# A change to a kernel

A Trainium2 kernel in raw Bass. Each change is traced through the code before it is run; then its result is given, and at the end why.

## The inputs

From the reference program:

~~~python
kernel_name = 'mk_cond_seq_d2_seqx_r4_9d95fd'
~~~

The reference program's inputs, by name, type and shape:

~~~text
x: float32 [8, 512, 256]
cond_1024: float32 [8, 256]
mask_BxS_bf1: bool [8, 512]
mask_BxS_bk0: bool [8, 512]
L0_cond_torus_dist: float32 [1, 512, 512]
L0_cond_ln1_g: float32 [256]
L0_cond_ln1_b: float32 [256]
L0_cond_Wqkv: float32 [256, 768]
L0_cond_Wout: float32 [256, 256]
L0_cond_torus_scale: float32 [16]
L0_cond_ln2_g: float32 [256]
L0_cond_ln2_b: float32 [256]
L0_cond_W1: float32 [256, 1024]
L0_cond_b1: float32 [1024]
L0_cond_W2: float32 [1024, 256]
L0_cond_b2: float32 [256]
L0_cond_Wt: float32 [256, 512]
L0_cond_bt: float32 [512]
L1_cond_qkv_w: float32 [256, 768]
L1_cond_proj_w: float32 [256, 256]
L1_cond_proj_b: float32 [256]
L1_cond_fc1_w: float32 [256, 1024]
L1_cond_fc1_b: float32 [1024]
L1_cond_fc2_w: float32 [1024, 256]
L1_cond_fc2_b: float32 [256]
L1_cond_ada1_w: float32 [256, 256]
L1_cond_ada1_b: float32 [256]
L1_cond_ada2_w: float32 [256, 1536]
L1_cond_ada2_b: float32 [1536]
~~~

## The kernel

This version passes the check below. Parts that the changes do not touch are left out, as marked.

~~~python
from contextlib import ExitStack
import concourse.bass as bass
from concourse import mybir
ALU = mybir.AluOpType
ACT = mybir.ActivationFunctionType
F32 = mybir.dt.float32
F32R = mybir.dt.float32r
U8 = mybir.dt.uint8
I32 = mybir.dt.int32
P = 128
EPS = 1e-5
PAD = 1e30
QUERY_SCALE = (-0.25, 0.25)
def build(nc, d, out):
    B, L, D = d["x"].shape
    H = d["L0_cond_torus_scale"].shape[0]
    F = d["L0_cond_W1"].shape[1]
    HD = D // H
    TT = L // P
    DC = D // P
    FCH = F // P
    HG = 4
    G = H // HG
    SLOT = P // HG
    TERMS = ((0, 0), (0, 1), (1, 0))
    HROWS = len(TERMS) * HD
    MASK_AT = 2 * HROWS
    KROWS = MASK_AT + 1
    UNITS = 2 * H
    HALF = L // 2
# ... lines 31 to 33 left out
    EARLY = L - P
    PEAK_AT = KROWS
    ALL_ROWS = KROWS + 4
    ROWS_LOADED = 4 * 16
    STORED = 2 * len(TERMS) * 16
    N = 2 * B
    DENSE = 3
    assert HD == 16 and TT == 4 and DC == 2 and G == 4 and FCH == 8
    FIRST = {0: [("v", 0)], 1: [("v", 1)], 2: [("t3", 0), ("t3", 1)], 4: [("v", 2)], 5: [("v", 3), ("t1", 0)],
             6: [("t1", 1)], 7: [("wout", 0)], 8: [("wout", 1)], 9: [("wout", 2)], 10: [("wout", 3)],
             11: [("qk", 0)], 12: [("qk", 1)], 13: [("qk", 2)], 14: [("qk", 3)], 15: [("t2", 0), ("t2", 1)],
             17: [("up", 0), ("up", 1), ("up", 2), ("up", 3)], 21: [("up", 4), ("up", 5), ("up", 6), ("up", 7)],
             27: [("down", 0)], 30: [("down", 1)], 32: [("down", 2)], 35: [("down", 3)]}
    STEPS = UNITS + 5
    FIRST_DOWN = {25: (0, 2), 26: (2, 5), 27: (5, 8), 28: (8, 12), 29: (12, 14), 30: (14, 17), 31: (17, 20),
# ... lines 49 to 59 left out
    ANY = {0: [("v", 0), ("v", 1)], 1: [("t3", 0), ("t3", 1)], 2: [("v", 2), ("v", 3)], 3: [("t1", 0), ("t1", 1)],
# ... lines 61 to 64 left out
    ANY_DOWN = {25 + n: (4 * n, 4 * n + 4) for n in range(FCH)}
    ANY_NORM = {2: ("norm", 1), 8: ("stats", 0), 10: ("norm", 0)}
    ATTEND = 7
    OUT = 8
    TOKENS = 9
# ... lines 70 to 83 stand in the diff
        for n in range(N):
            order += listed(FIRST if n < B else second, n)
# ... lines 86 to 92 left out
    with ExitStack() as ctx:
        def sb(name, shape, dt=F32):
            return ctx.enter_context(nc.sbuf_tensor(name, shape, dt))
# ... lines 96 to 99 left out
        def dram(name, shape, dt=F32):
            return nc.dram_tensor(name, shape, dt, kind="Internal").ap()
        x_mid = dram("x_mid", (B, L, D))
        qk_rows = dram("qk_rows", (N, 2, H, HROWS, L))
        mod_rows = dram("mod_rows", (B, 4 * D))
        flags = dram("flags", (1, 1), I32)
        score = ctx.enter_context(nc.psum_tensor("score", [P, 2, L], F32))
        score_bank = [score[:, i, :] for i in range(2)]
        pair_scores = score[:, :, :].rearrange("p a b -> p (a b)").rearrange("p (t a k) -> p t a k", t=TT, a=2)
        turned_bank = [ps(f"turned{i}") for i in range(2)]
        pv_bank = ps("pv")
        token_bank = pv_bank[:, HALF:L]
        dense_bank = [ps(f"dense{i}") for i in range(DENSE)]
        w_qkv = sb("w_qkv", [P, 2, DC, 3 * D], F32R)
        w_out = sb("w_out", [P, 2, DC, D], F32R)
        w_up = sb("w_up", [P, 2, DC, F], F32R)
        w_down = sb("w_down", [P, FCH, D])
        up_bias = sb("up_bias", [P, FCH])
        down_bias = sb("down_bias", [P, D])
        out_bias = sb("out_bias", [P, D])
        ident = sb("ident", [P, P])
# ... lines 121 to 128 stand in the diff
            return shifted[:, i, :, :].rearrange("p a (c n) -> p (a c) n", n=D)
        x_in_t = sb("x_in_t", [P, TT, D])
        x_res = sb("x_res", [P, TT, D])
# ... lines 132 to 139 left out
        qk_high = sb("qk_high", [P, 4, L], F32R)
        qk_low = sb("qk_low", [P, 4, L], F32R)
        q_rows = sb("q_rows", [ALL_ROWS, G, HG // 2, L], F32R)
        k_rows = sb("k_rows", [ALL_ROWS, 2, HG // 2, 2, L], F32R)
        v_ext = sb("v_ext", [P, TT, H, SLOT])
        bias = sb("bias", [P, 2, 2, L])
# ... lines 146 to 152 left out
        hidden = sb("hidden", [P, FCH, L])
# ... lines 154 to 164 left out
        mask_neg = sb("mask_neg", [1, L], F32R)
        mask_col = sb("mask_col", [P, TT], U8)
        mask_colf = sb("mask_colf", [P, TT])
# ... lines 168 to 176 stand in the diff
        early_any = sb("early_any", [1, 1])
        early_flag = sb("early_flag", [1, 1], I32)
        cond_t = sb("cond_t", [P, DC, B])
# ... lines 180 to 193 stand in the diff
                 "early_ready", "early_turned", "flag_step", "flag_ready", "mod_stored", "flag_stored",
                 "x_loaded", "res_loaded", "mask_loaded", "mask_ready", "col_loaded", "col_ready", "vmask_ready",
                 "mod_loaded", "halves_stored0", "halves_stored1", "base_free", "group0_loaded", "group1_loaded", "few0_loaded", "few1_loaded", "few2_loaded", "few3_loaded",
# ... lines 197 to 224 left out
        def used(piece, n):
            return s[f"dense_used{place(piece, n) % DENSE}"]
# ... lines 227 to 231 left out
        def piece_read(eng, piece, n):
            eng.wait_ge(s[f"dense_used{place(piece, n) % DENSE}"], place(piece, n) // DENSE + 1)
        def piece_ready(eng, piece, n):
            eng.wait_ge(s["dense_ready"], place(piece, n) + 1)
        def halves_ready(eng, name, n):
            if n < B and name != "t3":
                eng.wait_ge(s[name + "_low"], DC * n + DC)
            else:
                for c in range(DC):
# ... lines 241 to 258 stand in the diff
        @block.sync
        def _(sp):
            def load_x(m):
                if m >= B:
                    sp.wait_ge(s["y_stored"], 16 * (m - B + 1))
                src = d["x"][m] if m < B else x_mid[m - B]
                sp.dma_start(x_in_t[:, :, :], src.rearrange("(t p) n -> p t n", p=P)).then_inc(s["x_loaded"], 16)
# ... lines 266 to 276 left out
            def load_mask(m):
                rows = d["mask_BxS_bf1"] if m < B else d["mask_BxS_bk0"]
                sp.dma_start(mask_row[:, :], rows[m % B:m % B + 1, :]).then_inc(s["mask_loaded"], 16)
                if m >= B:
                    with nc.allow_non_contiguous_dma(reason="the mask laid on partitions"):
                        sp.dma_start(mask_col[:, :], rows[m - B].rearrange("(t p) -> p t", p=P))\
                            .then_inc(s["col_loaded"], 16)
            def store_half(m, c):
                piece_read(sp, ("qk", c), m)
                heads = slice(H // 2 * (c // 2), H // 2 * (c // 2) + H // 2)
                for r, term in enumerate(TERMS):
                    src = (qk_high, qk_low)[term[c % 2]]
                    sp.dma_start(qk_rows[m, c % 2, heads, HD * r:HD * r + HD, :], src[:, c, :].bitcast(F32))\
                        .then_inc(s[f"halves_stored{c // 2}"], 16)
            def load_few(m, g):
# ... lines 292 to 297 left out
                sp.dma_start(q_rows[0:MASK_AT, g, :, :].bitcast(F32),
                             qk_rows[m, 0, heads, :, :].rearrange("(h a) r n -> (a r) h n", a=2)).then_inc(loaded, 16)
                for a in range(2):
                    sp.dma_start(k_rows[HROWS * a:HROWS * a + HROWS, g % 2, :, a, key_slot(g)].bitcast(F32),
                                 qk_rows[m, 1, heads, :, L - P:L].rearrange("(h a) r n -> a r h n", a=2)[a])\
                        .then_inc(loaded, 16)
# ... lines 304 to 310 stand in the diff
                if m > 0 or g > 1:
                    sp.wait_ge(s["scores_ready"], TILES * m + TILES // G * (g - 1))
                loaded = s[f"group{g % 2}_loaded"]
                heads = slice(HG * g, HG * (g + 1))
                sp.dma_start(q_rows[0:MASK_AT, g % 2, :, :].bitcast(F32),
                             qk_rows[m, 0, heads, :, :].rearrange("(h a) r n -> (a r) h n", a=2)).then_inc(loaded, 16)
                for a in range(2):
                    sp.dma_start(k_rows[HROWS * a:HROWS * a + HROWS, g % 2, :, a, :].bitcast(F32),
                                 qk_rows[m, 1, heads, :, :].rearrange("(h a) r n -> a r h n", a=2)[a])\
                        .then_inc(loaded, 16)
                sp.dma_start(k_rows[MASK_AT:KROWS, g % 2, :, :, :].rearrange("p h a n -> p (h a) n").bitcast(F32),
                             mask_neg[:, :].bitcast(F32).unsqueeze(1).broadcast_to([1, HG, L])).then_inc(loaded, 16)
# ... lines 323 to 331 left out
            def store_y(m):
# ... lines 333 to 342 left out
                dst = x_mid[m] if m < B else out[m - B]
# ... lines 344 to 395 stand in the diff
                if n == B:
# ... lines 397 to 423 left out
                if n == B:
                    store_y(B - 1)
                    piece_read(sp, ("up", FCH - 1), B - 1)
                    piece_read(sp, ("up", FCH - 2), B - 1)
# ... lines 428 to 434 stand in the diff
            def turn(n):
# ... lines 436 to 440 left out
                if n > 0:
                    if n > 1:
                        sp.wait_ge(s["y_ready"], n - 1)
                    if n == 1:
                        sp.wait_ge(s["mod_stored"], 16)
# ... lines 446 to 462 left out
                if n < B:
                    load_group(n, 3)
# ... lines 465 to 470 stand in the diff
                    load_group(n + 1, 1)
# ... lines 472 to 481 left out
                if n == B:
                    store_y(B - 1)
                    piece_read(sp, ("up", FCH - 1), B - 1)
                    piece_read(sp, ("up", FCH - 2), B - 1)
# ... lines 486 to 492 stand in the diff
                    load_res(N - 1)
# ... lines 494 to 498 left out
        def _(pool):
# ... lines 500 to 530 left out
            def mask(m):
                pool.wait_ge(s["mask_loaded"], 16 * m + 16)
                pad = -PAD if m < B else PAD
                pool.tensor_scalar(mask_neg[:, :], mask_row[:, :], pad, -pad,
                                   ALU.mult, ALU.add).then_inc(s["mask_ready"], 1)
                pool.wait_ge(s["mask_ready"], m + 1)
            def value_mask(m):
# ... lines 538 to 541 left out
                pool.tensor_copy(v_ext[:, :, :, HD], mask_colf[:, :].unsqueeze(2).broadcast_to([P, TT, H]))\
# ... lines 543 to 548 stand in the diff
                    pool.wait_ge(s["res_loaded"], 16 * m + 16)
# ... lines 550 to 556 left out
            def prologue():
                pool.memset(ident[:, :], 0.0).then_inc(s["pool_consts"], 1)
                pool.memset(minus_half[:, :], -0.5).then_inc(s["pool_consts"], 1)
                pool.wait_ge(s["pool_consts"], 1)
# ... lines 561 to 574 stand in the diff
                    for t in range(TT):
# ... lines 576 to 612 left out
            def turn(n):
                if short(n):
                    short_turn(n)
                    return
                if n < B:
                    make_bias(n, 0)
                    make_bias(n, 1)
                    for k in range(UNITS):
                        subtract_max(n, k)
                        if k + 2 < UNITS and not bias_by_act(k + 2):
                            make_bias(n, k + 2)
                        if k == 2 and n + 1 < B:
                            inverse_std(n + 1, 0)
                        if k == 11 and n > 0:
                            inverse_std(n - 1, 1)
                        if k in ADD_BIAS and n > 0:
                            add_bias(n - 1, ADD_BIAS[k])
                        if k == 18:
                            pool.wait_ge(s["bias_ready"], 24 * n + k + 3 - (k + 3) // 4)
                            mask(n + 1)
                    if n + 1 == B:
                        value_mask(B)
                    return
                back(n - 1)
                if n + 1 < N:
                    mask(n + 1)
                    value_mask(n + 1)
                if n > B:
                    inverse_std(n - 1, 1)
# ... lines 642 to 653 left out
        def _(pe):
# ... lines 655 to 661 left out
            def transposes(bank, src, c):
                for t in range(TT):
                    mm = pe.transpose(bank[:, P * t:P * t + P], src[:, t, P * c:P * c + P], ident[:, :])
                return mm
            def down_chunks(m, first, last):
                for i, c in (divmod(x, FCH) for x in range(first, last)):
                    piece = ("down", i)
# ... lines 669 to 675 stand in the diff
                                   w_down[:, c, :], start=(c == 0), stop=(c == FCH - 1))
                    if c == FCH - 1:
                        mm.then_inc(s["dense_ready"], 1)
            def dense(piece, m):
# ... lines 680 to 682 left out
                bank = bank_of(piece, m)
# ... lines 684 to 690 stand in the diff
                        pe.wait_ge(s["x_loaded"], 16 * m + 16)
                elif name == "qk" and i == 0:
# ... lines 693 to 696 left out
                elif name == "wout" and i == 0:
                    pe.wait_ge(s["out_split"], part)
# ... lines 699 to 704 left out
                elif name == "up" and i == 0:
# ... lines 706 to 712 stand in the diff
                    mm = products(bank[:, :], [(halves(w_qkv, c, slice(col, col + P)), halves(feat_a, c, every))
                                               for c in range(DC)])
                elif name == "v":
                    mm = products(bank[:, 0:D], [(halves(feat_a, c, tokens), halves(w_qkv, c, slice(2 * D, 3 * D)))
# ... lines 717 to 806 left out
            def attend_heads(n, g):
# ... lines 808 to 810 left out
                pe.wait_ge(s["probs_ready"], TILES * n + TT * HG * (g + 1))
# ... lines 812 to 816 left out
                mm.then_inc(s["probs_used"], 2)
            def heads_to_tokens(n, g):
                pe.wait_ge(s["head_out_ready"], GQ * n + 2 * g + 2)
                for t in range(TT):
# ... lines 821 to 854 stand in the diff
                        attended = p >= 5 and p % 2 == 1
                        if 2 <= p < 2 + H // 2:
# ... lines 857 to 898 left out
        def _(act):
            def take_high(wide, raw, loaded, high, part):
                act.wait_ge(s[loaded], 16 * part)
                act.activation(wide[:, 0, :, :], raw, ACT.Copy).then_inc(s[high], 1)
            def take_qkv_high(c):
                act.wait_ge(s["wqkv_loaded"], 48)
# ... lines 905 to 911 stand in the diff
                if name in ("t1", "t2", "t3"):
                    high = (feat_a if name == "t1" else feat_m)[:, 0, i, :]
                    if m < B and name != "t3":
                        if name == "t1":
                            if m == 0 and i == 0:
# ... lines 917 to 923 stand in the diff
                        act.activation(high, feat_tmp[:, i, :], ACT.Copy).then_inc(s[name + "_high"], 1)
                    else:
                        act.activation(high, bank[:, :], ACT.Copy).then_inc(s[name + "_high"], 1)
                elif name == "qk":
# ... lines 928 to 930 left out
                    act.activation(qk_high[:, i, :], bank[:, :], ACT.Copy,
                                   scale=QUERY_SCALE[m // B] if i % 2 == 0 else 1.0).then_inc(s["qk_high"], 1)
                elif name == "v":
# ... lines 934 to 937 left out
                    act.activation(v_ext[:, i, :, 0:HD], bank[:, 0:D].rearrange("p (h e) -> p h e", h=H),
                                   ACT.Copy, scale=1.0 if m < B else mask_colf[:, i:i + 1])\
# ... lines 940 to 946 stand in the diff
                h = HG * (u // 8) + u % 4
# ... lines 948 to 950 left out
                act.activation(bias[:, u % 2, :, :], dist[:, 2 * half:2 * half + 2, :], ACT.Copy,
                               scale=scale[:, h:h + 1]).then_inc(s["act_bias_ready"], 1)
            def exps(n, u):
                if u == 0 and n > 0:
                    act.wait_ge(s["probs_used"], GQ * n)
                elif u >= RING and (u - RING) % HG == 0:
                    act.wait_ge(s["probs_used"], GQ * n + (u - RING) // HG + 1)
# ... lines 958 to 981 left out
            def normalize(m):
                act.wait_ge(s["norm_shift_ready"], m - B + 1)
                act.wait_ge(s["y_stored"], 16 * m)
                for t in range(TT):
                    ins = act.activation(x_norm[:, t, :], branches[1][:, t, :], ACT.Identity,
                                         scale=rstd[:, 1, t:t + 1], bias=norm_shift[:, t:t + 1])
                ins.then_inc(s["normed"], 1)
            def take_heads_out(n, g):
                act.wait_ge(s["probs_used"], GQ * n + 2 * g + 2)
# ... lines 991 to 1009 stand in the diff
                if short(n):
# ... lines 1011 to 1030 left out
                for k in range(STEPS):
# ... lines 1032 to 1036 left out
                        exps(n, k - 1)
                    if n < B and k + 2 < UNITS and bias_by_act(k + 2):
# ... lines 1039 to 1044 stand in the diff
                for gq in range(GQ):
                    if OUT + 4 * gq >= STEPS:
# ... lines 1047 to 1056 left out
        def _(dve):
            def take_low(wide, raw, high, split, part):
                dve.wait_ge(s[high], part)
                dve.tensor_tensor(wide[:, 1, :, :], raw, wide[:, 0, :, :].bitcast(F32), ALU.subtract)\
                    .then_inc(s[split], 1)
# ... lines 1062 to 1124 left out
            def first_norm(what, i, m):
                if i == 0 and what == "stats":
                    dve.wait_ge(s["x_loaded"], 16 * m + 16)
                    norm_stats(m, 0, x_in_t)
                elif i == 0:
                    if m > 2:
                        dve.wait_ge(s["y_stored"], 16 * (m - 2))
                    norm_apply(m, 0, x_in_t)
                elif what == "stats":
                    last_tiles_read("wout", m)
                    norm_stats(m, 1, x_res)
                else:
                    if m + 2 < B:
                        piece_ready(dve, ("t1", DC - 1), m + 2)
                    else:
                        dve.wait_ge(s["y_stored"], 16 * m)
                    norm_apply(m, 1, x_res)
            def second_norm(what, i, m, tiles=range(TT)):
                if what == "stats":
                    last_tiles_read(("wout", "down")[i], m)
# ... lines 1145 to 1169 left out
            def dense(piece, m):
                name, i = piece
                bank = bank_of(piece, m)
                if name in ("t1", "t2", "t3"):
# ... lines 1174 to 1178 left out
                    else:
                        dve.tensor_tensor(feat[:, 1, i, :], bank[:, :], feat[:, 0, i, :].bitcast(F32),
                                          ALU.subtract).then_inc(used(piece, m), 1)
                elif name == "qk":
                    dve.wait_ge(s["qk_high"], 4 * m + i + 1)
                    dve.scalar_tensor_tensor(out=qk_low[:, i, :], in0=bank[:, :],
# ... lines 1185 to 1194 stand in the diff
                        tile_stats(piece, m, 0)
                elif name == "down":
# ... lines 1197 to 1203 stand in the diff
                    dst, other = (x_norm, x_res[:, i, :]) if m < B else \
                        (branches[1] if short(m) else branch, down_bias[:, :])
                    dve.tensor_tensor(dst[:, i, :], other, bank[:, 0:D], ALU.add).then_inc(used(piece, m), 1)
# ... lines 1207 to 1209 left out
                        last_tiles_read("down", m)
# ... lines 1211 to 1267 left out
            def divide_heads(n, g):
# ... lines 1269 to 1272 left out
                dve.reciprocal(inv_sum[:, :, :], heads[:, :, :, HD]).then_inc(s["inv_ready"], 2)
# ... lines 1274 to 1278 left out
            def prologue():
# ... lines 1280 to 1327 stand in the diff
                        for piece, m in pieces(HEADS, 3 * p, n):
# ... lines 1329 to 1356 left out
                for k in range(STEPS):
# ... lines 1358 to 1368 left out
                    if n >= B and k in ANY_NORM:
# ... lines 1370 to 1372 left out
                        elif n == B and i == 0:
# ... lines 1374 to 1379 stand in the diff
                    if DIVIDE + 4 * gq >= STEPS:
# ... lines 1381 to 1425 left out
~~~

## The check

Each version is built for the chip and then run in the instruction-level simulator with its race detector on. The run must end, and the outputs must be finite and agree with the reference within bounds. A version can fail by a data race, a semaphore race, a deadlock, NaN or inf, wrong values, a read of memory that it has not written, or a refusal by the build. The simulator fills memory that was never written with NaN and refuses most reads of bytes that still belong to an earlier tile.

## Change 1, to the kernel above

~~~diff
--- before.py
+++ after.py
@@ -70,14 +70,24 @@
     DIVIDE = 10
     TURN = 2
     FRONT = ("t1", "qk")
+    MODULATION = {19: [("ada", 0)], 20: [("ada", 1)], 22: [("ada", 2)]}
+    SPLIT_AT = 29
+    VECTORS = ("L0_cond_bt", "L0_cond_ln1_g", "L0_cond_ln1_b", "L0_cond_ln2_g", "L0_cond_ln2_b", "L1_cond_ada1_b",
+               "L0_cond_b1")
+    TIME, LN1, LN2, ADA1, UP = 0, 2, 4, 6, 7
+    VECTOR_ROWS = 11
     BACK = ("t3", "wout", "t2", "up", "down")
     def bias_by_act(u):
         return u % 4 == 3
     def pass_of(piece, n):
+        if piece[0] == "ada":
+            return 0 if n == 0 else None
         m = n - 1 if piece[0] in BACK else n + 1 if piece[0] in FRONT else n
         return m if 0 <= m < N else None
     def listed(table, n):
         return [(p, pass_of(p, n)) for k in sorted(table) for p in table[k] if pass_of(p, n) is not None]
+    for k, added in MODULATION.items():
+        FIRST[k] = FIRST.get(k, []) + added
     PLACE = []
     for second in (HEADS, ANY):
         order = listed(FIRST, -1)
@@ -121,8 +131,7 @@
         minus_half = sb("minus_half", [P, TT])
         scale = sb("scale", [P, H])
         dist = sb("dist", [P, TT, L])
-        ln1_gb = sb("ln1_gb", [P, 2, DC])
-        ln2_gb = sb("ln2_gb", [P, 2, DC])
+        columns = sb("columns", [P, DC, VECTOR_ROWS])
         ab = sb("ab", [P, 2, DC, B])
         shifted = sb("shifted", [P, 3, 2, L])
         def shifted_rows(i):
@@ -168,9 +177,9 @@
         staged = probs[:, :, :, :].rearrange("p a b c -> p (a b c)")
         raw_qkv = staged[:, 0:6 * D].rearrange("p (c n) -> p c n", c=DC)
         raw_qkv_2 = [rows[:, :, :].rearrange("p a b -> p (a b)")[:, 0:3 * D] for rows in (x_norm, attn)]
-        raw_out = [staged[:, 6 * D:8 * D].rearrange("p (c n) -> p c n", c=DC),
+        raw_out = [hidden[:, 4, :].rearrange("p (c n) -> p c n", c=DC),
                    dist[:, 0, :].rearrange("p (c n) -> p c n", c=DC)]
-        raw_up = [staged[:, 8 * D:16 * D].rearrange("p (c n) -> p c n", c=DC),
+        raw_up = [hidden[:, 0:4, :].rearrange("p a b -> p (a b)").rearrange("p (c n) -> p c n", c=DC),
                   bias[:, :, :, :].rearrange("p c a b -> p c (a b)")]
         all_masks = sb("all_masks", [B, EARLY], U8)
         early_max = sb("early_max", [B, 1])
@@ -180,14 +189,17 @@
         cond_g = sb("cond_g", [P, DC, B])
         u_t = sb("u_t", [P, DC, B])
         tp = sb("tp", [P, 4, B])
-        bt_col = sb("bt_col", [P, 4])
-        ada1_col = sb("ada1_col", [P, DC])
         w_t = attn[:, :, :].rearrange("p a b -> p (a b)").rearrange("p (c n) -> p c n", c=DC)
         ada1 = x_res[:, 0:2, :]
         ada2 = hidden[:, 0:6, :].rearrange("p a b -> p (a b)").rearrange("p (c n) -> p c n", c=DC)
-        ada = shifted[0:B, :, :, :].rearrange("p a b c -> p (a b c)")[:, 0:6 * D]
+        ada = w_down[0:B, :, :].rearrange("p a b -> p (a b)")[:, 0:6 * D]
+        vectors = x_res[0:VECTOR_ROWS, 2, :]
+        cond = x_res[0:B, 3, :]
+        vectors_bank = score_bank[1][:, 0:DC * VECTOR_ROWS].rearrange("p (c r) -> p c r", c=DC)
+        cond_bank = score_bank[0][:, 0:DC * B].rearrange("p (c b) -> p c b", c=DC)
         mod_out = x_res[0:B, :, :].rearrange("p a b -> p (a b)")
-        names = ("cond_loaded", "wqkv_loaded", "dist_loaded", "rest_loaded", "wout_loaded", "wup_loaded",
+        names = ("cond_loaded", "cond_turned", "cond_copied", "vectors_loaded", "vectors_turned", "columns_ready",
+                 "wt_loaded", "ada1_loaded", "part_stored", "zeros_set", "wqkv_loaded", "dist_loaded", "rest_loaded", "wout_loaded", "wup_loaded",
                  "down_loaded", "ada_loaded", "masks_loaded", "qkv_high", "out_high", "up_high",
                  "qkv_split", "out_split", "up_split", "pool_consts", "ones_set", "value_ones", "cond_ready", "tp_ready",
                  "ab_ready", "ab_step", "ada1_ready", "silu_ready", "ada_ready", "ada_step", "mod_ready",
@@ -241,18 +253,16 @@
                     piece_read(eng, (name, c), n)
         def run(eng, prologue, turn, epilogue):
             prologue()
-            for n in range(B):
-                turn(n)
             eng.wait_ge(s["flag_stored"], 16)
             flag = eng.value_load(flags[0:1, 0:1], min_val=0, max_val=1)
             with eng.If(flag > 0):
                 chosen["any"] = 1
-                for n in range(B, N):
+                for n in range(N):
                     turn(n)
                 epilogue()
                 chosen["any"] = 0
             with eng.Else():
-                for n in range(B, N):
+                for n in range(N):
                     turn(n)
                 epilogue()
         block = ctx.enter_context(nc.Block())
@@ -304,7 +314,10 @@
                 sp.dma_start(k_rows[MASK_AT:KROWS, g % 2, :, :, key_slot(g)].rearrange("p h a n -> p (h a) n").bitcast(F32),
                              mask_neg[:, L - P:L].bitcast(F32).unsqueeze(1).broadcast_to([1, HG, P])).then_inc(loaded, 16)
             def load_group(m, g):
-                sp.wait_ge(s[f"halves_stored{g // 2}"], STORED * (m + 1))
+                if m == 0 and g == 0:
+                    sp.wait_ge(s["part_stored"], STORED)
+                else:
+                    sp.wait_ge(s[f"halves_stored{g // 2}"], STORED * (m + 1))
                 if g == 2:
                     sp.sem_inc(s["base_free"], 1)
                 sp.wait_ge(s["mask_ready"], m + 1)
@@ -344,52 +357,53 @@
                 sp.dma_start(dst.rearrange("(t p) n -> p t n", p=P), src[:, :, :]).then_inc(s["y_stored"], 16)
             def load(dst, src, loaded):
                 sp.dma_start(dst, src).then_inc(s[loaded], 16)
-            def load_down(pre, down, up_b, down_b):
+            def load_down(pre, down, down_b):
                 load(w_down[:, :, :], d[pre + down].rearrange("(c p) n -> p c n", p=P), "down_loaded")
-                load(up_bias[:, :], d[pre + up_b].rearrange("(c p) -> p c", p=P), "down_loaded")
                 load(down_bias[:, :], d[pre + down_b].unsqueeze(0).broadcast_to([P, D]), "down_loaded")
             def prologue():
-                with nc.allow_non_contiguous_dma(reason="small vectors laid on partitions"):
-                    load_x(0)
-                    load_mask(0)
-                    load(cond_t[:, 0, :], d["cond_1024"][:, 0:P].rearrange("b p -> p b"), "cond_loaded")
-                    load(cond_t[:, 1, :], d["cond_1024"][:, P:D].rearrange("b p -> p b"), "cond_loaded")
-                    load(w_t, d["L0_cond_Wt"].rearrange("(c p) n -> p c n", p=P), "cond_loaded")
-                    load(bt_col[:, :], d["L0_cond_bt"].rearrange("(c p) -> p c", p=P), "cond_loaded")
-                    load(ln1_gb[:, 0, :], d["L0_cond_ln1_g"].rearrange("(c p) -> p c", p=P), "cond_loaded")
-                    load(ln1_gb[:, 1, :], d["L0_cond_ln1_b"].rearrange("(c p) -> p c", p=P), "cond_loaded")
-                    load(raw_qkv, d["L0_cond_Wqkv"].rearrange("(c p) n -> p c n", p=P), "wqkv_loaded")
-                    load(scale[:, :], d["L0_cond_torus_scale"].unsqueeze(0).broadcast_to([P, H]), "dist_loaded")
-                    load(dist[:, :, :], d["L0_cond_torus_dist"][0].rearrange("(t p) k -> p t k", p=P), "dist_loaded")
-                    load(ada1, d["L1_cond_ada1_w"].rearrange("(c p) n -> p c n", p=P), "ada_loaded")
-                    load(ada1_col[:, :], d["L1_cond_ada1_b"].rearrange("(c p) -> p c", p=P), "ada_loaded")
-                    load(ada2, d["L1_cond_ada2_w"].rearrange("(c p) n -> p c n", p=P), "ada_loaded")
-                    load(ada, d["L1_cond_ada2_b"].unsqueeze(0).broadcast_to([B, 6 * D]), "ada_loaded")
-                    load(all_masks[:, :], d["mask_BxS_bk0"][:, 0:EARLY], "masks_loaded")
-                    load(ln2_gb[:, 0, :], d["L0_cond_ln2_g"].rearrange("(c p) -> p c", p=P), "rest_loaded")
-                    load(ln2_gb[:, 1, :], d["L0_cond_ln2_b"].rearrange("(c p) -> p c", p=P), "rest_loaded")
-                    load(out_bias[:, :], d["L1_cond_proj_b"].unsqueeze(0).broadcast_to([P, D]), "rest_loaded")
-                    load(raw_out[0], d["L0_cond_Wout"].rearrange("(c p) n -> p c n", p=P), "wout_loaded")
-                    load(raw_up[0], d["L0_cond_W1"].rearrange("(c p) n -> p c n", p=P), "wup_loaded")
-                    load_down("L0_cond_", "W2", "b1", "b2")
+                load(cond, d["cond_1024"], "cond_loaded")
+                load_x(0)
+                load(w_t, d["L0_cond_Wt"].rearrange("(c p) n -> p c n", p=P), "wt_loaded")
+                load(raw_qkv, d["L0_cond_Wqkv"].rearrange("(c p) n -> p c n", p=P), "wqkv_loaded")
+                load(all_masks[:, :], d["mask_BxS_bk0"][:, 0:EARLY], "masks_loaded")
+                load_mask(0)
+                load(scale[:, :], d["L0_cond_torus_scale"].unsqueeze(0).broadcast_to([P, H]), "dist_loaded")
+                load(ada1, d["L1_cond_ada1_w"].rearrange("(c p) n -> p c n", p=P), "ada1_loaded")
+                load(dist[:, :, :], d["L0_cond_torus_dist"][0].rearrange("(t p) k -> p t k", p=P), "dist_loaded")
+                sp.wait_ge(s["flag_ready"], 1)
+                sp.dma_start(flags, early_flag[:, :]).then_inc(s["flag_stored"], 16)
                 x_free(0)
                 load_x(1)
-                store_half(0, 0)
-                store_half(0, 1)
-                sp.wait_ge(s["ones_set"], 2)
+                piece_read(sp, ("qk", 0), 0)
+                for r, term in enumerate(TERMS):
+                    sp.dma_start(qk_rows[0, 0, 0:HG, HD * r:HD * r + HD, :],
+                                 (qk_high, qk_low)[term[0]][0:HG * HD, 0, :].bitcast(F32)).then_inc(s["part_stored"], 16)
+                sp.wait_ge(s["ones_set"], 1)
+                sp.wait_ge(s["zeros_set"], 1)
                 load_group(0, 0)
+                for c in range(2):
+                    for r, term in enumerate(TERMS):
+                        src = (qk_high, qk_low)[term[c]]
+                        sp.dma_start(qk_rows[0, c, HG:2 * HG, HD * r:HD * r + HD, :],
+                                     src[HG * HD:2 * HG * HD, c, :].bitcast(F32)).then_inc(s["halves_stored0"], 16)
+                load_group(0, 1)
                 store_half(0, 2)
                 store_half(0, 3)
-                load_group(0, 1)
-                sp.wait_ge(s["mod_ready"], 1)
-                sp.dma_start(mod_rows, mod_out).then_inc(s["mod_stored"], 16)
-                sp.wait_ge(s["flag_ready"], 1)
-                sp.dma_start(flags, early_flag[:, :]).then_inc(s["flag_stored"], 16)
+                load(ada2, d["L1_cond_ada2_w"].rearrange("(c p) n -> p c n", p=P), "ada_loaded")
+                load(ada, d["L1_cond_ada2_b"].unsqueeze(0).broadcast_to([B, 6 * D]), "ada_loaded")
                 for a in range(2):
                     for x in range(2):
                         at = PEAK_AT + 2 * a + x
                         sp.dma_start(k_rows[at:at + 1, :, :, a, :].bitcast(F32),
                                      q_rows[MASK_AT:KROWS, 0:2, :, :].bitcast(F32)).then_inc(s["row_ones"], 16)
+                load(out_bias[:, :], d["L1_cond_proj_b"].unsqueeze(0).broadcast_to([P, D]), "rest_loaded")
+            def load_rest():
+                piece_ready(sp, ("ada", 2), 0)
+                load(raw_out[0], d["L0_cond_Wout"].rearrange("(c p) n -> p c n", p=P), "wout_loaded")
+                load(raw_up[0], d["L0_cond_W1"].rearrange("(c p) n -> p c n", p=P), "wup_loaded")
+                sp.wait_ge(s["mod_ready"], 1)
+                sp.dma_start(mod_rows, mod_out).then_inc(s["mod_stored"], 16)
+                load_down("L0_cond_", "W2", "b2")
             def short_turn(n):
                 sp.wait_ge(s["halves_stored1"], STORED * (n + 1))
                 sp.sem_inc(s["base_free"], 1)
@@ -428,7 +442,8 @@
                     piece_ready(sp, ("down", TT - 1), B - 1)
                     sp.wait_ge(s["bias_added"], TT * B)
                     with nc.allow_non_contiguous_dma(reason="small vectors laid on partitions"):
-                        load_down("L1_cond_", "fc2_w", "fc1_b", "fc2_b")
+                        load_down("L1_cond_", "fc2_w", "fc2_b")
+                        load(up_bias[:, :], d["L1_cond_fc1_b"].rearrange("(c p) -> p c", p=P), "down_loaded")
                 if n + 1 < N:
                     load_few(n + 1, 2)
                     load_few(n + 1, 3)
@@ -465,6 +480,8 @@
                     next_mask(n + 1)
                     for c in range(4):
                         store_half(n + 1, c)
+                    if n == 0:
+                        load_rest()
                     load_group(n + 1, 0)
                     if n > 0:
                         store_y(n - 1)
@@ -486,7 +503,8 @@
                     piece_ready(sp, ("down", TT - 1), B - 1)
                     sp.wait_ge(s["bias_added"], TT * B)
                     with nc.allow_non_contiguous_dma(reason="small vectors laid on partitions"):
-                        load_down("L1_cond_", "fc2_w", "fc1_b", "fc2_b")
+                        load_down("L1_cond_", "fc2_w", "fc2_b")
+                        load(up_bias[:, :], d["L1_cond_fc1_b"].rearrange("(c p) -> p c", p=P), "down_loaded")
             def epilogue():
                 store_y(N - 2)
                 if not short(N - 1):
@@ -543,6 +561,7 @@
                     .then_inc(s["vmask_ready"], 1)
             def add_bias(m, t):
                 pool.wait_ge(s["norm_ready1"], m + 1)
+                pool.wait_ge(s["down_loaded"], 32)
                 pool.tensor_tensor(x_res[:, t, :], x_res[:, t, :], down_bias[:, :], ALU.add).then_inc(s["bias_added"], 1)
             def add_shift(m, i):
                 if i == 0:
@@ -561,14 +580,10 @@
                 pool.affine_select(out=ident[:, :], in_=ident[:, :], compare_op=ALU.not_equal, fill=1.0, base=0,
                                    pattern=[[-1, P]], channel_multiplier=1).then_inc(s["pool_consts"], 1)
                 pool.wait_ge(s["pool_consts"], 3)
+                pool.memset(q_rows[MASK_AT:ALL_ROWS, :, :, :].bitcast(F32), 1.0).then_inc(s["ones_set"], 1)
                 mask(0)
                 inverse_std(0, 0)
-                pool.memset(q_rows[MASK_AT:ALL_ROWS, :, :, :].bitcast(F32), 1.0).then_inc(s["ones_set"], 1)
-                pool.wait_ge(s["ones_set"], 1)
-                pool.memset(k_rows[:, :, :, :, :].bitcast(F32), 0.0).then_inc(s["ones_set"], 1)
-                pool.wait_ge(s["ones_set"], 2)
                 pool.wait_ge(s["dist_loaded"], 32)
-                pool.wait_ge(s["down_loaded"], 48)
             def back(m):
                 if m < B:
                     inverse_std(m, 1)
@@ -669,7 +684,7 @@
                     if i == 0 and c == 0:
                         for last_up in range(DENSE):
                             piece_read(pe, ("up", FCH - 1 - last_up), m)
-                        pe.wait_ge(s["down_loaded"], 48 if m < B else 96)
+                        pe.wait_ge(s["down_loaded"], 32 if m < B else 80)
                     if c == 0:
                         bank_free(pe, piece, m)
                     mm = pe.matmul(bank_of(piece, m)[:, 0:D], hidden[:, c, P * i:P * i + P],
@@ -684,7 +699,10 @@
                 tokens = slice(P * i, P * i + P)
                 every = slice(0, L)
                 part = 1 + m // B
-                if name == "t1":
+                if name == "ada" and i == 0:
+                    pe.wait_ge(s["ada_loaded"], 32)
+                    pe.wait_ge(s["silu_ready"], DC)
+                elif name == "t1":
                     if m < B:
                         pe.wait_ge(s["norm_ready0"], m + 1)
                     else:
@@ -706,7 +724,11 @@
                     pe.wait_ge(s["up_split"], part)
                     halves_ready(pe, "t2", m)
                 bank_free(pe, piece, m)
-                if name == "t1":
+                if name == "ada":
+                    for k in range(DC):
+                        mm = pe.matmul(bank[0:B, :], u_t[:, k, :], ada2[:, k, L * i:L * i + L],
+                                       start=(k == 0), stop=(k == DC - 1))
+                elif name == "t1":
                     mm = transposes(bank, x_norm if m < B else x_in_t, i)
                 elif name == "qk":
                     col = D * (i % 2) + P * (i // 2)
@@ -821,34 +843,39 @@
                     mm = pe.transpose(pv_bank[:, P * t:P * t + P], all_out[:, P * t:P * t + P], ident[:, :])
                 mm.then_inc(s["token_ready"], 2)
             def prologue():
-                pe.wait_ge(s["cond_loaded"], 16 * 6)
+                pe.wait_ge(s["pool_consts"], 3)
+                pe.wait_ge(s["cond_loaded"], 16)
+                for c in range(DC):
+                    mm = pe.transpose(cond_bank[:, c, :], cond[:, P * c:P * c + P], ident[0:B, 0:B])
+                mm.then_inc(s["cond_turned"], 1)
+                pe.wait_ge(s["vectors_loaded"], 16 * len(VECTORS))
+                for c in range(DC):
+                    mm = pe.transpose(vectors_bank[:, c, :], vectors[:, P * c:P * c + P],
+                                      ident[0:VECTOR_ROWS, 0:VECTOR_ROWS])
+                mm.then_inc(s["vectors_turned"], 1)
+                pe.wait_ge(s["early_ready"], 1)
+                pe.transpose(turned_bank[1][0:1, 0:B], early_max[:, :], ident[0:B, 0:B]).then_inc(s["early_turned"], 1)
+                pe.wait_ge(s["wt_loaded"], 16)
                 pe.wait_ge(s["cond_ready"], 1)
                 for c in range(4):
                     for k in range(DC):
                         mm = pe.matmul(token_bank[:, B * c:B * c + B], w_t[:, k, P * c:P * c + P], cond_g[:, k, :],
                                        start=(k == 0), stop=(k == DC - 1))
                 mm.then_inc(s["tp_ready"], 1)
-                pe.wait_ge(s["pool_consts"], 3)
                 for piece, m in listed(FIRST, -1):
                     dense(piece, m)
-                pe.wait_ge(s["ada_loaded"], 16 * 4)
+                pe.wait_ge(s["ada1_loaded"], 16)
+                pe.wait_ge(s["cond_copied"], 1)
                 for c in range(DC):
                     for k in range(DC):
-                        mm = pe.matmul(pv_bank[:, B * c:B * c + B], ada1[:, k, P * c:P * c + P], cond_t[:, k, :],
+                        mm = pe.matmul(pv_bank[:, 64 + B * c:64 + B * c + B], ada1[:, k, P * c:P * c + P], cond_t[:, k, :],
                                        start=(k == 0), stop=(k == DC - 1))
                 mm.then_inc(s["ada1_ready"], 1)
-                pe.wait_ge(s["early_ready"], 1)
-                pe.transpose(turned_bank[1][0:1, 0:B], early_max[:, :], ident[0:B, 0:B]).then_inc(s["early_turned"], 1)
+                pe.wait_ge(s["flag_step"], 1)
                 pe.wait_ge(s["silu_ready"], DC)
-                for c in range(3):
-                    for k in range(DC):
-                        mm = pe.matmul((score_bank[0], score_bank[1], turned_bank[0])[c][0:B, :], u_t[:, k, :],
-                                       ada2[:, k, L * c:L * c + L], start=(k == 0), stop=(k == DC - 1))
-                    mm.then_inc(s["ada_ready"], 1)
-                pe.wait_ge(s["ada_step"], 3)
-                pe.wait_ge(s["flag_step"], 1)
                 pe.wait_ge(s["value_ones"], 1)
-                pe.wait_ge(s["ones_set"], 2)
+                pe.wait_ge(s["ones_set"], 1)
+                pe.wait_ge(s["zeros_set"], 1)
             def turn(n):
                 if short(n):
                     for p in range(HEAD_STEPS):
@@ -905,7 +932,7 @@
                 act.activation(w_qkv[:, 0, c, :], raw_qkv_2[c], ACT.Copy).then_inc(s["qkv_high"], 1)
             def dense(piece, m):
                 name, i = piece
-                if name in ("wout", "down"):
+                if name in ("wout", "down", "ada"):
                     return
                 bank = bank_of(piece, m)
                 piece_ready(act, piece, m)
@@ -917,7 +944,7 @@
                                 act.wait_ge(s["ab_ready"], 1)
                             factor, offset = (ab[:, x, i, m:m + 1] for x in range(2))
                         else:
-                            factor, offset = (ln2_gb[:, x, i:i + 1] for x in range(2))
+                            factor, offset = (columns[:, i, LN2 + x:LN2 + x + 1] for x in range(2))
                         act.activation(feat_tmp[:, i, :], bank[:, :], ACT.Identity, scale=factor, bias=offset)\
                             .then_inc(used(piece, m), 1)
                         piece_read(act, piece, m)
@@ -940,7 +967,7 @@
                         .then_inc(used(piece, m), 1)
                 elif name == "up":
                     if i == 0:
-                        act.wait_ge(s["down_loaded"], 48 if m < B else 96)
+                        act.wait_ge(s["down_loaded"], 32 if m < B else 80)
                     act.activation(hidden[:, i, :], bank[:, :], ACT.Gelu_apprx_tanh if m < B else ACT.Gelu,
                                    bias=up_bias[:, i:i + 1]).then_inc(used(piece, m), 1)
             def make_bias(n, u):
@@ -991,19 +1018,31 @@
                 act.wait_ge(s["attn_ready"], GQ * n + 2 * g)
                 act.activation(all_out, pv_bank[:, :], ACT.Copy).then_inc(s["head_out_ready"], 2)
             def prologue():
-                act.wait_ge(s["cond_loaded"], 16 * 6)
+                row = 0
+                for name in VECTORS:
+                    rows = d[name].shape[0] // D
+                    act.dma_start(vectors[row:row + rows, :], d[name].rearrange("(r n) -> r n", n=D))\
+                        .then_inc(s["vectors_loaded"], 16)
+                    row += rows
+                act.wait_ge(s["cond_copied"], 1)
                 act.activation(cond_g[:, :, :], cond_t[:, :, :], ACT.Gelu_apprx_tanh).then_inc(s["cond_ready"], 1)
+                act.wait_ge(s["pool_consts"], 3)
+                act.activation(k_rows[:, :, :, :, :].rearrange("p s q a (x n) -> p (s q a x) n", n=P),
+                               ident[0:ALL_ROWS, :].unsqueeze(1).broadcast_to([ALL_ROWS, 32, P]), ACT.Copy, scale=0.0)\
+                    .then_inc(s["zeros_set"], 1)
                 take_high(w_qkv, raw_qkv, "wqkv_loaded", "qkv_high", 1)
                 for piece, m in listed(FIRST, -1):
                     dense(piece, m)
-                act.wait_ge(s["ada_loaded"], 16 * 4)
+                    if piece == ("qk", 1):
+                        piece_read(act, piece, 0)
+                        for r, term in enumerate(TERMS):
+                            act.dma_start(qk_rows[0, 1, 0:HG, HD * r:HD * r + HD, :],
+                                          (qk_high, qk_low)[term[1]][0:HG * HD, 1, :].bitcast(F32))\
+                                .then_inc(s["part_stored"], 16)
                 act.wait_ge(s["ada1_ready"], 1)
                 for c in range(DC):
-                    act.activation(u_t[:, c, :], pv_bank[:, B * c:B * c + B], ACT.Silu,
-                                   bias=ada1_col[:, c:c + 1]).then_inc(s["silu_ready"], 1)
-                take_high(w_out, raw_out[0], "wout_loaded", "out_high", 1)
-                take_high(w_up, raw_up[0], "wup_loaded", "up_high", 1)
-                act.wait_ge(s["rest_loaded"], 48)
+                    act.activation(u_t[:, c, :], pv_bank[:, 64 + B * c:64 + B * c + B], ACT.Silu,
+                                   bias=columns[:, c, ADA1:ADA1 + 1]).then_inc(s["silu_ready"], 1)
                 act.wait_ge(s["dist_loaded"], 32)
                 act.wait_ge(s["value_ones"], 1)
             def turn(n):
@@ -1039,6 +1078,9 @@
                         make_bias(n, k + 2)
                     if n == B - 1 and k in (6, 7):
                         take_qkv_high(k - 6)
+                    if n == 0 and k == SPLIT_AT:
+                        take_high(w_out, raw_out[0], "wout_loaded", "out_high", 1)
+                        take_high(w_up, raw_up[0], "wup_loaded", "up_high", 1)
                     if n == B and k == 15:
                         piece_ready(act, ("wout", TT - 1), n - 1)
                         take_high(w_out, raw_out[1], "wout_loaded", "out_high", 2)
@@ -1185,10 +1227,18 @@
                                              scalar=QUERY_SCALE[m // B] if i % 2 == 0 else 1.0,
                                              in1=qk_high[:, i, :].bitcast(F32), op0=ALU.mult,
                                              op1=ALU.subtract).then_inc(used(piece, m), 1)
+                elif name == "ada":
+                    piece_ready(dve, piece, m)
+                    dve.tensor_tensor(ada[:, L * i:L * i + L], bank[0:B, :], ada[:, L * i:L * i + L], ALU.add)\
+                        .then_inc(used(piece, m), 1)
+                    if i == 2:
+                        modulation()
                 elif name == "wout":
                     if i == 0 and m < B:
                         dve.wait_ge(s["res_loaded"], 16 * m + 16)
                     piece_ready(dve, piece, m)
+                    if i == 0 and m >= B:
+                        dve.wait_ge(s["rest_loaded"], 16)
                     dst, other = (x_res, x_res[:, i, :]) if m < B else (branch, out_bias[:, :])
                     dve.tensor_tensor(dst[:, i, :], other, bank[:, 0:D], ALU.add).then_inc(used(piece, m), 1)
                     if short(m):
@@ -1197,7 +1247,7 @@
                     if m < B:
                         dve.wait_ge(s["bias_added"], TT * m + i + 1)
                     elif i == 0:
-                        dve.wait_ge(s["down_loaded"], 96)
+                        dve.wait_ge(s["down_loaded"], 80)
                     piece_ready(dve, piece, m)
                     if short(m) and i == 0:
                         dve.wait_ge(s["normed"], m - B)
@@ -1280,48 +1330,50 @@
                 dve.memset(v_ext[:, :, :, :], 0.0).then_inc(s["value_ones"], 1)
                 dve.wait_ge(s["value_ones"], 1)
                 dve.memset(v_ext[:, :, :, HD], 1.0).then_inc(s["value_ones"], 1)
+                dve.wait_ge(s["masks_loaded"], 16)
+                dve.tensor_reduce(early_max[:, :], all_masks[:, :], mybir.AxisListType.X, ALU.max)\
+                    .then_inc(s["early_ready"], 1)
+                dve.wait_ge(s["cond_turned"], 1)
+                dve.tensor_copy(cond_t[:, :, :], cond_bank).then_inc(s["cond_copied"], 1)
                 first_norm("stats", 0, 0)
-                dve.wait_ge(s["cond_loaded"], 16 * 6)
+                dve.wait_ge(s["vectors_turned"], 1)
+                dve.tensor_copy(columns[:, :, :], vectors_bank).then_inc(s["columns_ready"], 1)
+                dve.tensor_copy(up_bias[:, :].rearrange("p (r c) -> p c r", c=DC), vectors_bank[:, :, UP:VECTOR_ROWS])\
+                    .then_inc(s["columns_ready"], 1)
+                dve.wait_ge(s["early_turned"], 1)
+                dve.tensor_reduce(early_any[:, :], turned_bank[1][0:1, 0:B], mybir.AxisListType.X, ALU.max)\
+                    .then_inc(s["flag_step"], 1)
+                dve.wait_ge(s["flag_step"], 1)
+                dve.tensor_copy(early_flag[:, :], early_any[:, :]).then_inc(s["flag_ready"], 1)
+                first_norm("norm", 0, 0)
+                dve.wait_ge(s["columns_ready"], 2)
                 dve.wait_ge(s["tp_ready"], 1)
-                dve.tensor_tensor(tp[:, :, :], token_bank[:, 0:4 * B].rearrange("p (c b) -> p c b", c=4),
-                                  bt_col[:, :].unsqueeze(2).broadcast_to([P, 4, B]), ALU.add).then_inc(s["ab_step"], 1)
+                for r in range(2):
+                    ins = dve.tensor_tensor(tp[:, 2 * r:2 * r + 2, :],
+                                            token_bank[:, 2 * B * r:2 * B * r + 2 * B].rearrange("p (c b) -> p c b", c=DC),
+                                            columns[:, :, TIME + r:TIME + r + 1].broadcast_to([P, DC, B]), ALU.add)
+                ins.then_inc(s["ab_step"], 1)
                 dve.wait_ge(s["ab_step"], 1)
                 dve.tensor_scalar_add(tp[:, 0:2, :], tp[:, 0:2, :], 1.0).then_inc(s["ab_step"], 1)
                 dve.wait_ge(s["ab_step"], 2)
                 for x in range(2):
                     ins = dve.tensor_tensor(ab[:, x, :, :], tp[:, 0:2, :],
-                                            ln1_gb[:, x, :].unsqueeze(2).broadcast_to([P, DC, B]), ALU.mult)
+                                            columns[:, :, LN1 + x:LN1 + x + 1].broadcast_to([P, DC, B]), ALU.mult)
                 ins.then_inc(s["ab_step"], 1)
                 dve.wait_ge(s["ab_step"], 3)
                 dve.tensor_tensor(ab[:, 1, :, :], ab[:, 1, :, :], tp[:, 2:4, :], ALU.add).then_inc(s["ab_ready"], 1)
-                first_norm("norm", 0, 0)
                 take_low(w_qkv, raw_qkv, "qkv_high", "qkv_split", 1)
                 for piece, m in listed(FIRST, -1):
                     dense(piece, m)
-                dve.wait_ge(s["masks_loaded"], 16)
-                dve.tensor_reduce(early_max[:, :], all_masks[:, :], mybir.AxisListType.X, ALU.max)\
-                    .then_inc(s["early_ready"], 1)
-                dve.wait_ge(s["early_turned"], 1)
-                dve.tensor_reduce(early_any[:, :], turned_bank[1][0:1, 0:B], mybir.AxisListType.X, ALU.max)\
-                    .then_inc(s["flag_step"], 1)
-                dve.wait_ge(s["flag_step"], 1)
-                dve.tensor_copy(early_flag[:, :], early_any[:, :]).then_inc(s["flag_ready"], 1)
+            def modulation():
                 for c in range(3):
-                    dve.wait_ge(s["ada_ready"], c + 1)
-                    bank = (score_bank[0], score_bank[1], turned_bank[0])[c]
-                    dve.tensor_tensor(ada[:, L * c:L * c + L], bank[0:B, :], ada[:, L * c:L * c + L], ALU.add)\
-                        .then_inc(s["ada_step"], 1)
-                dve.wait_ge(s["ada_step"], 3)
+                    piece_read(dve, ("ada", c), 0)
                 for i in range(2):
                     shift, factor, gate = (ada[:, (3 * i + x) * D:(3 * i + x + 1) * D] for x in range(3))
                     dve.scalar_tensor_tensor(out=mod_out[:, 2 * i * D:(2 * i + 1) * D], in0=factor, scalar=1.0,
                                              in1=gate, op0=ALU.add, op1=ALU.mult)
                     ins = dve.tensor_tensor(mod_out[:, (2 * i + 1) * D:(2 * i + 2) * D], shift, gate, ALU.mult)
                 ins.then_inc(s["mod_ready"], 1)
-                take_low(w_out, raw_out[0], "out_high", "out_split", 1)
-                take_low(w_up, raw_up[0], "up_high", "up_split", 1)
-                dve.wait_ge(s["rest_loaded"], 48)
-                dve.wait_ge(s["mod_ready"], 1)
             def turn(n):
                 if short(n):
                     for p in range(HEAD_STEPS):
@@ -1374,6 +1426,10 @@
                             first_norm(what, 1, n - 1)
                     if n == B - 1 and k in (7, 8):
                         take_qkv_low(k - 7)
+                    if n == 0 and k == SPLIT_AT + 1:
+                        take_low(w_out, raw_out[0], "out_high", "out_split", 1)
+                    if n == 0 and k == SPLIT_AT + 2:
+                        take_low(w_up, raw_up[0], "up_high", "up_split", 1)
                     if n == B and k == 16:
                         take_low(w_out, raw_out[1], "out_high", "out_split", 2)
                 for gq in range(GQ):
~~~

### Trace

1. Hunks in order.
- Tables: `MODULATION` puts three `ada` pieces into `FIRST`; `VECTORS` and its row offsets appear; `pass_of` handles `ada`.
- Buffers: `columns` replaces `ln1_gb`, `ln2_gb`, `bt_col`, `ada1_col`. `raw_out[0]`/`raw_up[0]` move to `hidden`, `ada` to `w_down`, and `vectors`/`cond` to `x_res`. Score banks hold two small transposes.
- `run`: all turns now sit inside If/Else.
- sp: new `load_group(0, 0)` wait, new prologue, `load_rest`, `load_down` without `up_bias`.
- Pool: zero memset dropped; `down_loaded` wait moved into `add_bias`.
- PE, ACT, DVE: `ada` becomes a dense piece, prologues are reordered, ACT zeroes `k_rows`, and the wout/wup splits move to turn 0.

2. Tables. `pass_of(("ada", i), n)` is 0 only at n = 0, so `listed(FIRST, -1)` holds only t1 and qk. Keys 19, 20, 22 are below STEPS = 37. `PLACE` is built after `FIRST` is extended, so the pieces have places. Back pieces at n = 0 have m = -1 and drop out of `listed`. The body of `pieces` is left out. ACT returns for `ada`, DVE does the single `then_inc(used(piece, m), 1)`, and PE computes into `bank[0:B, :]`. One increment per place holds.

3. Vector layout. Rows: bt 2, ln1 g and b at 2 and 3, ln2 at 4 and 5, ada1_b at 6, b1 F/D = 4 at 7 to 10; total 11. Each row turns into DC = 2 columns, 22 floats in one bank. The `up_bias` view "p (r c) -> p c r" puts element r*256 + c*128 + p at chunk 2r + c, which matches "(c p)". bt chunk 2r + c matches `tp[:, 2r:2r+2]`, with `token_bank` columns 2Br to 2Br+2B. Values agree.

4. Prologue order and cycles. ACT first issues seven DMAs (7*16 = 112, PE's wait). PE waits `pool_consts` 3, `cond_loaded`, vectors, then `early_ready`. DVE does the early reduce after `masks_loaded`, and only then waits `cond_turned`. sp issues the cond, x, w_t, qkv and mask loads before its first wait, `flag_ready`. DVE reaches that through `vectors_turned`, `early_turned` and x statistics, none needing later sp work. Then `first_norm("norm")` needs Pool's `inverse_std`, after `mask(0)`, whose load is issued. ACT waits `cond_copied`, and tp follows `cond_ready`. No cycle.

5. PSUM. Cond is in score bank 0, vectors in bank 1, early in `turned_bank[1]`. Could turn 0 scores overwrite a bank DVE still reads? DVE issues every such read no later than the reduce carrying `flag_step`, and PE waits `flag_step` before turns. The Trainium skill's VectorE text says a next op does not start until the pipe empties, and its PSUM page calls that queue strict FIFO. Closed. Could `ada1` into `pv_bank[:, 64+...]` meet DVE's tp read of the same bank? The ada1 matmul follows qk pieces, and qk needs the low halves of t1, which DVE writes after tp is read. Closed. SiLU's read is ahead of PE's `silu_ready` wait.

6. Zeroing. `k_rows` is [101, 2, 2, 2, 512], 4096 elements per partition; 32*128 agrees. ident is finite and ready by `pool_consts` 3, so scale 0 gives 0. sp waits `zeros_set` and `ones_set` before loading any group and before the row-ones DMAs, and PE waits for both too. `ones_set` reaches only 1, and the printed waits were lowered to 1.

7. Early half store. STORED = 96. `part_stored` gets three sp DMAs (q) and three ACT DMAs (k), 96 in all, waited only at the full value. Heads 0 to 3 are rows 0:64. The second loop stores rows 64:128 for c = 0 and 1, adding 96 to `halves_stored0`. Does sp read qk chunk 1 without waiting for it? Its preceding `load_group(0, 0)` waits for the ACT stores, which ACT issues after `piece_read(act, ("qk", 1), 0)`. Does pass 1 overwrite `qk_high` too soon? Lines 928 to 930 are left out; a wait on `halves_stored0` at 96 would cover the part stores too, since sp issued the second loop after `part_stored` was full.

8. Aliases.
- `ada2` takes hidden[0:6]. The raw loads start after `piece_ready(sp, ("ada", 2), 0)`, so PE has finished reading. raw_up is 4*512 = 2*1024 and raw_out 512 = 2*256.
- The up result first overwrites hidden in turn 1, after PE's `up_split`, which follows DVE's `take_low` at k = 31.
- `ada` is 1536 of the 2048 floats in `w_down`; `load_down` waits `mod_ready`. DVE's read of `ada` follows PE's `ada_loaded` 32 through `dense_ready`.
- `mod_out` overwrites vectors, cond and ada1 in `x_res`. All those PE reads precede the ada matmuls that DVE waits for. The printed guard before turn 1 reuse is `mod_stored` 16 at n == 1.

9. Does `load_rest` deadlock turn 0? It follows `store_half(1, c)`, whose qk pieces run at k = 11 to 14. It waits for ada 2 at k = 22, issues both raw loads, then waits `mod_ready`, which DVE posts in that same piece. ACT blocks on the raw loads only at k = 29; DVE at 30 and 31. `load_group(1, 0)` comes later and feeds turn 1. The ada2 load itself is in the sp prologue. No wait points backwards.

10. Counts. First `load_down` gives 2*16 = 32; the second adds 32 and up_bias 16: 80. PE, ACT and DVE use 32 and 80, Pool 32. The second load follows `bias_added` TT*B and the last down piece, so it cannot satisfy the first-round waits. `up_bias` for the first layer is ordered to ACT through `ab_ready`. `rest_loaded` is 16 and DVE waits for it before the first `out_bias` use at m >= B.

11. All turns in the branch. Each engine waits `flag_stored` 16 and loads its own flag; sp stores the flag in its prologue before anything that depends on turns. Does `chosen["any"] = 1` alter passes n < B? `order` uses `FIRST` for n < B in both cases. The body of `short` is left out; printed lines show no dependence for early passes beyond it.

12. DMA legality. The vectors are contiguous rows on partitions 0 to 10, ACT may issue HWDGE copies, and the newly unguarded loads have a contiguous last dimension. Transposes take partition-0 operands, and DVE inputs pair one PSUM tensor with one SBUF tensor.

13. No fault was met. The riskiest new access is the raw wout/wup load over `hidden` while ada2 lives there; `piece_ready(sp, ("ada", 2), 0)` closes it. The second is the sp store of qk chunk 1, closed by `sp.wait_ge(s["part_stored"], STORED)`. The remaining doubt is in left-out lines around `short` and the qk waits. The forecast is a pass.

Verdict before the run: it passes the check (chance of passing: 77 in 100).

### Result

The version passed the check. It also gave the right result on a Trainium2 chip.

## Why change 1 passed

A near version failed with a data race:

~~~text
PsumBankConflict: PSUM bank conflict (core 0): DVE READ(pv) and the earlier Activation READ(pv) both use PSUM bank 4, partitions 0-31, and nothing orders them: the earlier instruction is Activation instruction #8 and engine DVE is only synchronized with Activation instructions through #0.
Prior Instruction I-29710 : ACT Activation wait:S[cond_turned]>=1 out=[dt.float32@cond_g_set:[[16, 128], [1, 16]]] in=[dt.float32@pv_set:[[512, 128], [1, 16]], 0, 1, 0] func=ActivationFunctionType.Gelu_apprx_tanh  update:S[cond_ready]++1
[cut]
~~~

From that version to this one:

~~~diff
--- before.py
+++ after.py
@@ -196,6 +196,6 @@
         vectors = x_res[0:VECTOR_ROWS, 2, :]
         cond = x_res[0:B, 3, :]
-        vectors_bank = pv_bank[:, 32:32 + DC * VECTOR_ROWS].rearrange("p (c r) -> p c r", c=DC)
-        cond_bank = pv_bank[:, 0:DC * B].rearrange("p (c b) -> p c b", c=DC)
+        vectors_bank = score_bank[1][:, 0:DC * VECTOR_ROWS].rearrange("p (c r) -> p c r", c=DC)
+        cond_bank = score_bank[0][:, 0:DC * B].rearrange("p (c b) -> p c b", c=DC)
         mod_out = x_res[0:B, :, :].rearrange("p a b -> p (a b)")
         names = ("cond_loaded", "cond_turned", "cond_copied", "vectors_loaded", "vectors_turned", "columns_ready",
@@ -1025,6 +1025,6 @@
                         .then_inc(s["vectors_loaded"], 16)
                     row += rows
-                act.wait_ge(s["cond_turned"], 1)
-                act.activation(cond_g[:, :, :], cond_bank, ACT.Gelu_apprx_tanh).then_inc(s["cond_ready"], 1)
+                act.wait_ge(s["cond_copied"], 1)
+                act.activation(cond_g[:, :, :], cond_t[:, :, :], ACT.Gelu_apprx_tanh).then_inc(s["cond_ready"], 1)
                 act.wait_ge(s["pool_consts"], 3)
                 act.activation(k_rows[:, :, :, :, :].rearrange("p s q a (x n) -> p (s q a x) n", n=P),
~~~

The change turns the conditioning vector and the seven small vectors on PE, and both results must leave PSUM. The easiest place to break is that read. In the near version both results lie in `pv_bank`, and ACT computes `cond_g` straight from `cond_bank` after `cond_turned`. DVE also reads that bank: it copies `cond_t` behind the same `cond_turned`, and later copies `columns`. Waiting on one PE semaphore orders each reader after PE but not after the other reader. The message says so: DVE is "only synchronized with Activation instructions through #0", while the Gelu is #8. The printed part does not name the DVE instruction; the `cond_t` copy is likely.

The deciding rule is in the message and in the Trainium skill's PSUM page: two engines on one bank and quadrant collide, two reads included, whatever the columns.

Here `act.wait_ge(s["cond_copied"], 1)` is followed by a Gelu on `cond_t`, in SBUF, so in the prologue DVE alone reads the two score banks. The separate banks also keep PE's vector transposes away from DVE's `cond_t` read. ACT's later SiLU read of `pv_bank` is ordered behind DVE's `tp` read: `ab_ready` follows that read and ACT waits for it before its first t1 piece. The near version was not run on a chip.

The trace in hindsight. Step 5 came closest: it placed the transposes in the score banks and traced the `pv_bank` readers, but never asked whether ACT and DVE read one bank together for `cond_g`. Step 4 noted only that ACT "waits `cond_copied`".

Step 5 is false in "a next op does not start until the pipe empties": the same page adds that an op that is not held starts earlier. The order holds for score bank 0 through PE's own `cond_copied` wait, and for bank 1 through `dve.wait_ge(s["columns_ready"], 2)` ahead of the `tp` and `ab` work that PE's qk pieces depend on.

Step 10 is false in "PE, ACT and DVE use 32 and 80": DVE's printed wait is 80 only; for m < B it waits `bias_added`.

Step 12 is too broad in "DVE inputs pair one PSUM tensor with one SBUF tensor": the `ab` multiplies and `modulation()` read two SBUF tensors, all of which start at partition 0.

Steps 7 and 11 rested partly on left-out lines; the pass settles those doubts only for the tested inputs, in the arm that they take.

To carry over. When a prologue moves small results through PSUM, list every engine that reads each bank, reads included, and check that a semaphore orders the readers against each other and not only after the PE write.
